# A change to a kernel

A Trainium2 kernel in raw Bass. Each change is traced through the code before it is run; then its result is given, and at the end why.

## The inputs

From the reference program:

~~~python
kernel_name = 'mk_decoder_postln_d1_seqx_r4_299f48'
~~~

The reference program's inputs, by name, type and shape:

~~~text
x: float32 [8, 512, 256]
ctx_1024: float32 [8, 64, 256]
L0_attn_ln_g: float32 [256]
L0_attn_ln_b: float32 [256]
L0_attn_W_in: float32 [1024, 256]
L0_attn_conv_w: float32 [512, 4]
L0_attn_conv_b: float32 [512]
L0_attn_W_x: float32 [48, 512]
L0_attn_W_dt: float32 [512, 16]
L0_attn_dt_bias: float32 [512]
L0_attn_A_log: float32 [512, 16]
L0_attn_D: float32 [512]
L0_attn_W_out: float32 [256, 512]
L0_xattn_Wq: float32 [256, 256]
L0_xattn_Wk: float32 [256, 256]
L0_xattn_Wv: float32 [256, 256]
L0_xattn_gru_wih: float32 [768, 256]
L0_xattn_gru_whh: float32 [768, 256]
L0_xattn_gru_bih: float32 [768]
L0_xattn_gru_bhh: float32 [768]
L0_xattn_slot_norm_w: float32 [256]
L0_xattn_input_norm_w: float32 [256]
L0_ffn_W_fc: float32 [1024, 256]
L0_ffn_W_proj: float32 [256, 1024]
~~~

## The kernel

This version passes the check below. Parts that the changes do not touch are left out, as marked.

~~~python
from contextlib import ExitStack
import numpy as np
import concourse.bass as bass
from concourse import mybir
F32 = mybir.dt.float32
BF16 = mybir.dt.bfloat16
ALU = mybir.AluOpType
ACT = mybir.ActivationFunctionType
AX = mybir.AxisListType
P = 128
BATCH, L, E = 8, 512, 256
DIN, NS, DTR, KC = 512, 16, 16, 4
M = 64
F = 4 * E
NI = 3
ET, DT, FT, TT = E // P, DIN // P, F // P, L // P
BC = 2 * NS
PAIRS = NS // 2
GROUPS = DT * PAIRS
LAG = 2
# ... lines 21 to 27 stand in the diff
    one, beta = np.float32(THRESHOLD), np.float32(BETA)
    def spikes(y):
        mem, n = np.float32(0.0), 0
        for _ in range(STEPS):
            mem = beta * mem + y - one * np.float32(mem > one)
            n += int(mem > one)
        return n
    points = []
    for n in range(STEPS):
        low, high = (int(np.float32(y).view(np.uint32)) for y in (0.0, 4.0))
        while high - low > 1:
            mid = (low + high) // 2
            low, high = (mid, high) if spikes(np.uint32(mid).view(np.float32)) <= n else (low, mid)
# ... lines 41 to 45 left out
for _name, _n in (("conv_w", DT * KC), ("conv_b", DT), ("dt_bias", DT), ("A_log", DT * NS), ("D", DT),
# ... lines 47 to 49 left out
NCOLS = _at
COUNTS = """
next_stat next_aggr next_ve next_rs next_norm next_full xnT_ready u_full pre_full upad_zero uacc_ready conv_step uth_ready u_ready
z_full zth_ready sz_ready sp_abs sp_exp sp_ln dt_ready dtu_ready da_zero yt_ready yback_full
bc_kept bc_out cb_in0 cb_in1 cb_in2 cb_in3 cb_in4 cb_in5 cb_in6 cb_in7 b_in0 b_in1 b_in2 da_ready mul_done scan_done hc_done hsum_done ypost_done yz_done
op_half op_full res_done post_stat post_aggr post_ve post_rs post_norm post_full hT_loaded
# ... lines 56 to 62 stand in the diff
    with ExitStack() as ctx:
        def sb(name, shape, dt=F32):
            return ctx.enter_context(nc.sbuf_tensor(name, shape, dt))
        def ps(name, shape):
            return ctx.enter_context(nc.psum_tensor(name, shape, F32))
        w_in = sb("w_in", [P, ET, 2 * DIN])
        w_x = sb("w_x", [P, DT, P])
        w_dt = sb("w_dt", [P, P])
        w_out = sb("w_out", [P, DT, E])
        whh = sb("whh", [P, ET, 3 * E])
        wvih = sb("wvih", [P, ET, 3 * E])
        mqk = sb("mqk", [P, ET, E])
        w_fc = sb("w_fc", [P, ET, F])
        w_pr = sb("w_pr", [P, FT, E])
        cols = sb("cols", [P, NCOLS])
        neg_a = sb("neg_a", [P, DT * NS])
        half_b = sb("half_b", [P, 6])
        half_d = sb("half_d", [P, DT])
        g_scale = sb("g_scale", [P, ET])
        ident = sb("ident", [P, P])
# ... lines 83 to 95 stand in the diff
        yv = reg_y
        xin = sb("xin", [P, TT, E])
        u2 = sb("u2", [P, DT, L])
        sz = sb("sz", [P, DT, L])
# ... lines 100 to 106 stand in the diff
        x2 = sb("x2", [P, TT, E])
        x2_old = sb("x2_old", [P, TT, E])
        x2T = sb("x2T", [P, ET, L])
        xs = sb("xs", [P, 4, 2 * L])
        tr, tz, zh, nn = (xs[:, j, :] for j in range(4))
        one_z = dtu[:, 0:2, :].rearrange("p c t -> p (c t)")
        y_sb = sb("y_sb", [P, 2 * L])[:]
        reg_m = sb("reg_m", [P, 4 * L])
        mem, acc = reg_m[:, 0:2 * L], reg_m[:, 2 * L:4 * L]
        hid = reg_m[:].rearrange("p (f t) -> p f t", t=L)
        xres = tr.rearrange("p (i e) -> p i e", e=E)
        cnt = sb("cnt", [P, 2 * L], BF16)[:]
        sc = sb("sc", [M, L])
        ex = sb("ex", [2 * M, L])
        sums = sb("sums", [2 * M, 2])
        rc = sb("rc", [P, TT])
        rt = sb("rt", [M, L])
        gT = sb("gT", [P, ET, M])
        pnT = sb("pnT", [P, ET, M])
        vw = sb("vw", [2 * M, 3 * P])
        ctxt = sb("ctxt", [M, E])
# ... lines 128 to 133 stand in the diff
        px = ps("px", [P, 2, L])
        g_banks = (px[:, 0, :], px[:, 1, :], pb[:, 3, :])
# ... lines 136 to 141 stand in the diff
        late_weights_in = ctx.enter_context(nc.semaphore("late_weights_in"))
        weights_in = ctx.enter_context(nc.semaphore("weights_in"))
        consts_done = ctx.enter_context(nc.semaphore("consts_done"))
        params_done = ctx.enter_context(nc.semaphore("params_done"))
        setup_full = ctx.enter_context(nc.semaphore("setup_full"))
        setup_copied = ctx.enter_context(nc.semaphore("setup_copied"))
        a_done = ctx.enter_context(nc.semaphore("a_done"))
        arrived = ctx.enter_context(nc.semaphore("arrived"))
        resumed = ctx.enter_context(nc.semaphore("resumed"))
        go = ctx.enter_context(nc.semaphore("go"))
        def col(name, j):
            return cols[:, COLS[name].start + j:COLS[name].start + j + 1]
# ... lines 154 to 156 left out
        wih = xs[:, 2:4, :].rearrange("p a t -> p (a t)")[:, 0:ET * 3 * E].rearrange("p (k n) -> p k n", k=ET)
        def pair(half, q):
            return bc_dram[half, 2 * q:2 * q + 2, :].rearrange("n t -> (n t)").partition_broadcast(P)
        def k_rows(w):
            return w.rearrange("(k p) n -> p k n", p=P)
        loads = [(cols, cols_d), (w_in, k_rows(w_inT)), (w_x, k_rows(w_xT)), (w_dt, w_dtT)]
# ... lines 163 to 169 stand in the diff
            eng.wait_ge(go, nxt)
            eng.sem_inc(resumed, 1)
        def iterations(eng, body):
            for i in range(3):
                body(i, True, i >= 1, i >= 2, False)
            with eng.Fori(3, BATCH) as i:
                body(i, True, True, True, True)
            for i in range(BATCH, BATCH + 3):
                body(i, False, i == BATCH, i <= BATCH + 1, True)
        SLOTS = GROUPS + LAG + 1
        SPIKE_AT = spike_points()
        SPIKE_OPS = STEPS + 1
        UPS = FT // 2
        def chunk_end(g):
# ... lines 184 to 234 stand in the diff
                        slot_step(*step, back=chunks_back(position) if mamba else 0, spikes=spikes, mamba=mamba)
                    else:
                        slot_step(*step, spikes=spikes, ffn=ffn, mamba=mamba)
        @block.sync
        def _(sp_):
            sp_.dma_start(xin[:], tokens(x, 0)).then_inc(first_x_in, 16)
# ... lines 241 to 250 left out
            def store_out(i):
                sp_.wait_ge(s["out_norm"], TT)
                sp_.dma_start(tokens(out, i - 3), acc.rearrange("p (i e) -> p i e", e=E)).then_inc(s["out_store"], 16)
            def body(i, mamba, slots, ffn, spikes):
                waits = []
                if mamba:
# ... lines 257 to 261 left out
                    sp_.wait_ge(s["bc_kept"], 1)
                    for half in range(2):
                        sp_.dma_start(bc_dram[half], xp[Q * half + DTR:Q * (half + 1), :]).then_inc(s["bc_out"], 16)
# ... lines 265 to 278 left out
                if mamba:
                    if slots:
                        sp_.wait_ge(s["h_done"], NI)
                    else:
                        sp_.wait_ge(s["scan_done"], GROUPS)
# ... lines 284 to 293 left out
        def _(pool):
# ... lines 295 to 301 left out
            def rstd(name):
                pool.wait_ge(s[f"{name}_ve"], 1)
                pool.tensor_tensor(stats[name][3][:], stats[name][2][:], mhalf[:], ALU.pow).then_inc(s[f"{name}_rs"], 1)
# ... lines 305 to 307 left out
            def slot_step(step, k=0, j=0, back=0, ffn=False, spikes=False, mamba=False):
                if (step, k) == ("ctx", 0):
                    pool.wait_ge(s["c_ve"], 1)
                    pool.tensor_tensor(small[:, 2:3], small[:, 1:2], mhalf[0:M, 0:1], ALU.pow).then_inc(s["c_rs"], 1)
                elif step == "keep":
                    pool.wait_ge(s["z_ready"], 2 * k + 1)
                    pool.tensor_tensor(zh, tz, hT[:].rearrange("p a t -> p (a t)"), ALU.mult).then_inc(s["zh_done"], 1)
                elif step == "cand":
                    pool.wait_ge(s["n_ready"], ET * (k + 1))
                    pool.wait_ge(s["z_ready"], 2 * k + 2)
                    pool.tensor_tensor(nn, nn, one_z, ALU.mult).then_inc(s["nz_done"], 1)
# ... lines 319 to 321 left out
                elif (step, k) == ("final", 1):
                    rstd("x2")
                elif step == "out_stats":
                    rstd("out")
                elif step == "next_stats":
                    rstd("next")
                elif step == "dt":
                    step_size(k)
            def step_size(c):
                pool.wait_ge(s["sp_ln"], c + 1)
# ... lines 332 to 338 stand in the diff
                    pool.wait_ge(s["conv_step"], (KC - 1) * DT)
                    pool.memset(d_a[:, :, :, 0:1], 0.0).then_inc(s["da_zero"], 1)
                    step_size(0)
                filler("dt")
                for g in range(SLOTS):
                    if mamba and g < GROUPS:
                        q = g % PAIRS
                        pool.wait_ge(s["scan_done"], g + 1)
                        pool.wait_ge(s[f"cb_in{q}"], 16)
                        pool.tensor_tensor(h[:, g % HR], h[:, g % HR], cb[:, 2 * q:2 * q + 2], ALU.mult).then_inc(s["hc_done"], 1)
                    if mamba and chunk_end(g) is not None:
                        c = chunk_end(g)
                        pool.wait_ge(s["ypost_done"], c + 1)
                        pool.tensor_tensor(yv[:, c], yv[:, c], sz[:, c], ALU.mult).then_inc(s["yz_done"], 1)
                    filler(g)
                if mamba:
                    pool.wait_ge(s["scan_done"], GROUPS)
# ... lines 356 to 360 left out
        def _(pe):
# ... lines 362 to 374 left out
            def next_transposes():
                pe.wait_ge(s["next_norm"], TT)
# ... lines 377 to 392 left out
            def slot_step(step, k=0, j=0, back=0, ffn=False, spikes=False, mamba=False):
# ... lines 394 to 436 left out
                elif step == "gate_h":
                    if j == 1 and k == 0 and mamba:
                        pe.wait_ge(s["sp_abs"], DT)
# ... lines 440 to 445 left out
                elif step == "gate_x":
                    if j == 0:
                        pe.wait_ge(s["an_done"], k + 1)
                    rows = slice((j % 2) * M, (j % 2 + 1) * M)
                    pe.matmul(gate_bank[j], vw[rows, (j // 2) * P:(j // 2 + 1) * P], ex[rows], start=False, stop=True).then_inc(s["x_full"], 1)
# ... lines 451 to 455 left out
                elif step == "cand_x":
                    if j == 0:
                        pe.wait_ge(s["v1_done"], ET * (k + 1))
                    rows = slice(j * M, (j + 1) * M)
                    pe.matmul(cand_bank[j], vw[rows, 2 * P:3 * P], ex[rows], start=False, stop=True, skip_group_check=True).then_inc(s["x_full"], 1)
                elif step == "up":
                    ffn_up(k, j, back, mamba)
                elif step == "down":
                    ffn_down(k, j, back, mamba)
                elif step == "final":
                    if k == 0:
                        pe.wait_ge(s["h_done"], NI)
                        for i2 in range(TT):
                            for e in range(ET):
                                o = (i2 % 2) * E + e * P
                                mm = pe.transpose(px[:, i2 // 2, o:o + P], hT[:, e, i2 * P:(i2 + 1) * P], ident[:])
                        mm.then_inc(s["x_full"], 1)
                    if k == 2:
                        pe.wait_ge(s["x2_norm"], TT)
                        for e in range(ET):
                            for i2 in range(TT):
                                mm = pe.transpose(px[:, e, i2 * P:(i2 + 1) * P], x2[:, i2, e * P:(e + 1) * P], ident[:])
                            mm.then_inc(s["x_full"], 1)
            def x_proj():
                pe.wait_ge(s["u_ready"], DT)
                for c in range(DT):
                    mm = pe.matmul(pb[:, 2, :], w_x[:, c], u2[:, c], start=(c == 0), stop=(c == DT - 1))
                mm.then_inc(s["pre_full"], 1)
            def dt_proj():
# ... lines 485 to 491 stand in the diff
                mm.then_inc(s["z_full"], 1)
            def out_proj(c):
                for i2 in range(TT):
                    mm = pe.matmul(pb[:, i2, 0:E], yv[:, c, i2 * P:(i2 + 1) * P], w_out[:, c], start=(c == 0), stop=(c == DT - 1))
                    if c == DT - 1:
# ... lines 497 to 499 left out
            def unit_start(half, name, j, back, mamba):
                reads = reads_before(half, name, j) if mamba else reads_before(half, name, j) - 1
                if reads > 0:
                    pe.wait_ge(s["unit_read"], reads)
                if back:
                    pe.wait_ge(s["ypost_done"], back)
            def ffn_up(half, j, back, mamba):
                unit_start(half, "up", j, back, mamba)
                f = half * UPS + j
                for e in range(ET):
                    mm = pe.matmul(unit_bank(half, "up", j, mamba), w_fc[:, e, f * P:(f + 1) * P], x2T[:, e], start=(e == 0), stop=(e == ET - 1))
                mm.then_inc(s["f_full"], 1)
            def ffn_down(half, i2, back, mamba):
                unit_start(half, "down", i2, back, mamba)
                pe.wait_ge(s["f_sq"], UPS * (half + 1))
                bank = unit_bank(half, "down", i2, mamba)
                for j in range(UPS):
                    mm = pe.matmul(bank[:, (i2 % 2) * E:(i2 % 2 + 1) * E], hid[:, j, i2 * P:(i2 + 1) * P], w_pr[:, half * UPS + j],
                                   start=(j == 0), stop=(j == UPS - 1))
                mm.then_inc(s["fd_full"], 1)
# ... lines 520 to 527 stand in the diff
                        mm = pe.matmul(py[:, cols_], h[:, g % HR, j, cols_], ident[:], is_transpose=True,
                                       start=(q == 0 and j == 0 and i2 == 0), stop=(q == PAIRS - 1 and j == 1), skip_group_check=True)
                mm.then_inc(s["hsum_done"], 1)
            def y_back(c, reads):
                if reads:
                    pe.wait_ge(s["unit_read"], reads)
                pe.wait_ge(s["yt_ready"], c + 1)
                for i2 in range(TT):
                    mm = pe.transpose(pc[:, i2 * P:(i2 + 1) * P], yv[:, c, i2 * P:(i2 + 1) * P], ident[:])
# ... lines 537 to 543 stand in the diff
                        z_proj(c)
                filler("z")
                filler("u")
                if mamba:
                    x_proj()
                filler("x")
                if mamba:
                    pe.wait_ge(s["sz_ready"], DT)
                    dt_proj()
                filler("dt")
                for g in range(SLOTS):
                    if mamba:
                        if chunk_end(g) is not None:
                            y_back(chunk_end(g), reads_before_slot(g) if ffn else 0)
                        if LAG <= g < GROUPS + LAG:
                            hsum(g - LAG)
                        if g == MERGE_SLOT and not slots:
                            merge_weights()
                    filler(g)
                if mamba:
                    pe.wait_ge(s["scan_done"], GROUPS)
                    pe.wait_ge(s["yz_done"], DT - 1)
                    for c in range(DT - 1):
                        out_proj(c)
                filler("end")
                if mamba:
                    pe.wait_ge(s["yz_done"], DT)
                    out_proj(DT - 1)
                if mamba:
                    next_transposes()
                    pe.wait_ge(s["res_done"], TT)
                    u_proj(0)
                    u_proj(1)
                    pe.wait_ge(s["post_norm"], TT)
# ... lines 578 to 588 left out
        def _(act):
            def merge_weights():
                act.wait_ge(setup_full, 1)
                act.activation(mqk[:], px[:, :, 0:E], ACT.Copy).then_inc(setup_copied, 1)
                for e1 in range(ET):
                    act.wait_ge(setup_full, 2 + e1)
                    act.activation(wvih[:, e1, :].rearrange("p (j n) -> p j n", n=384), px[:, :, 0:384], ACT.Copy).then_inc(setup_copied, 1)
            act.wait_ge(weights_in, 16 * len(loads))
            act.activation(neg_a[:], cols[:, COLS["A_log"]], ACT.Exp).then_inc(a_done, 1)
            def next_copies():
                for e in range(ET):
                    act.wait_ge(s["next_full"], e + 1)
                    act.activation(xnT[:, e], (pc, py)[e][:], ACT.Identity, scale=col("ln_g", e), bias=col("ln_b", e)).then_inc(s["xnT_ready"], 1)
            def u_copies(j):
                act.wait_ge(s["u_full"], j + 1)
                act.activation(upad[:, j, KC - 1:], pb[:, j, :], ACT.Copy)
                act.activation(u2[:, j], pb[:, j, :], ACT.Identity, scale=col("conv_w", j * KC + KC - 1),
                               bias=col("conv_b", j)).then_inc(s["uacc_ready"], 1)
            next_copies()
            act.wait_ge(s["upad_zero"], 1)
# ... lines 609 to 615 stand in the diff
                    if k == 1:
                        act.wait_ge(s["x_full"], 1)
                        for e in range(ET):
                            act.activation(pnT[:, e], px[:, 0, e * M:(e + 1) * M], ACT.Copy, scale=col("input_w", e)).then_inc(s["pnT_ready"], 1)
                    if k == 2:
                        act.wait_ge(s["x_full"], 2)
                        for e in range(ET):
                            act.activation(gT[:, e], px[:, 1, e * M:(e + 1) * M], ACT.Copy, scale=g_scale[:, e:e + 1]).then_inc(s["g_ready"], 1)
                    if k == 3:
                        for j in range(2):
                            act.wait_ge(s["x_full"], 3 + j)
                            act.activation(vw[j * M:(j + 1) * M], px[0:M, j, 0:384], ACT.Copy).then_inc(s["vw_ready"], 1)
                    return
                f0 = 4 + XR * k
                if step == "sq":
# ... lines 631 to 633 left out
                elif step == "norm":
# ... lines 635 to 637 left out
                    act.activation(rt[:], px[M:2 * M, 0, :], ACT.Ln, scale=1.0 / E, bias=rms_eps[M:2 * M, :]).then_inc(s["lnss_done"], 1)
                    act.wait_ge(s["lnss_done"], k + 1)
                    act.activation(rt[:], rt[:], ACT.Exp, scale=-0.5).then_inc(s["rsb_done"], 1)
                elif step == "score":
                    act.wait_ge(s["sc_done"], k + 1)
                    for half in (slice(0, M), slice(M, 2 * M)):
                        act.activation(ex[half], sc[:], ACT.Exp, bias=small[:, 4:5], accum_out=sums[half, 0:1]).then_inc(s["ex_done"], 1)
                elif step == "gate_x":
                    act.wait_ge(s["x_full"], f0 + 4 + j)
                    act.activation(xs[:, j // 2, (j % 2) * L:(j % 2 + 1) * L], gate_bank[j], ACT.Tanh, scale=0.5,
                                   bias=half_b[:, j:j + 1]).then_inc(s["trz_ready"], 1)
                elif step == "reset":
                    act.wait_ge(s["trz_ready"], 4 * k + 2)
                    act.activation(tr, tr, ACT.Copy, scale=0.5, bias=0.5).then_inc(s["r_ready"], 1)
                elif step == "keep":
                    act.wait_ge(s["trz_ready"], 4 * k + 4)
                    act.activation(one_z, tz, ACT.Copy, scale=-0.5, bias=0.5)
                    act.activation(tz, tz, ACT.Copy, scale=0.5, bias=0.5).then_inc(s["z_ready"], 2)
                elif step == "up":
                    if spikes and k == 0 and j == 0:
                        act.wait_ge(s["out_norm"], TT)
                    if spikes and k == 0 and j == 2:
                        act.wait_ge(s["out_store"], 16)
                    act.wait_ge(s["f_full"], UPS * k + j + 1)
                    act.activation(hid[:, j], unit_bank(k, step, j, mamba), ACT.Relu).then_inc(s["unit_read"], 1)
                    act.wait_ge(s["unit_read"], reads_before(k, "up", j) + 1)
                    act.activation(hid[:, j], hid[:, j], ACT.Square).then_inc(s["f_sq"], 1)
                elif step == "down" and k == 0 and j % 2:
                    act.wait_ge(s["fd_full"], j + 1)
                    act.activation(y_sb[:, (j // 2) * L:(j // 2 + 1) * L], unit_bank(k, step, j, mamba), ACT.Copy).then_inc(s["unit_read"], 1)
                elif step == "keep_x2":
# ... lines 669 to 675 stand in the diff
                    for c in range(1, DT):
                        act.activation(sp[:, c], sp[:, c], ACT.Ln, bias=1.0).then_inc(s["sp_ln"], 1)
                elif step == "cand":
                    for j in range(ET):
                        act.wait_ge(s["x_full"], f0 + 10 + j)
                        act.activation(nn[:, j * L:(j + 1) * L], cand_bank[j], ACT.Tanh,
                                       bias=col("bih", 4 + j)).then_inc(s["n_ready"], 1)
                elif step == "final" and k == 3:
                    for e in range(ET):
                        act.wait_ge(s["x_full"], 4 + XR * NI + 2 + e)
# ... lines 686 to 692 stand in the diff
                    act.activation(dtu[:, j], u2[:, j], ACT.Tanh, scale=0.5).then_inc(s["uth_ready"], 1)
# ... lines 694 to 703 stand in the diff
                    z_tanh(2)
                    u_tanh(0)
                    u_tanh(1)
                    z_tanh(3)
                filler("z")
                if mamba:
                    u_tanh(2)
                    u_tanh(3)
                filler("u")
                if mamba or slots:
# ... lines 714 to 720 stand in the diff
                    act.wait_ge(s["sp_abs"], 1)
# ... lines 722 to 729 stand in the diff
                    if g == 0:
# ... lines 731 to 740 stand in the diff
                        if g == 0:
                            decay(0)
                        if g + 1 < GROUPS:
                            decay(g + 1)
# ... lines 745 to 751 stand in the diff
                    filler(g)
                filler("end")
                if mamba:
                    next_copies()
                    act.wait_ge(s["upad_zero"], 1)
                    u_copies(0)
                    u_copies(1)
                    if slots:
                        act.wait_ge(s["x_full"], 4 + XR * NI + 1)
                    for e in range(ET):
                        act.wait_ge(s["post_full"], e + 1)
                        act.activation(hT[:, e], px[:, e, :], ACT.Copy).then_inc(s["hT_loaded"], 1)
# ... lines 764 to 768 left out
        def _(dve):
            def norm_stats(name, src):
                st, mv, var, _ = stats[name]
                for i2 in range(TT):
                    dve.bn_stats(st[:, i2], src[:, i2]).then_inc(s[f"{name}_stat"], 1)
                dve.wait_ge(s[f"{name}_stat"], TT)
                for i2 in range(TT):
                    dve.bn_aggr(mv[:, i2], st[:, i2]).then_inc(s[f"{name}_aggr"], 1)
                dve.wait_ge(s[f"{name}_aggr"], TT)
                dve.tensor_scalar(var[:], mv[:, :, 1], LN_EPS, None, ALU.add).then_inc(s[f"{name}_ve"], 1)
            def norm_apply(name, src, dst):
                _, mv, _, rstd = stats[name]
                dve.wait_ge(s[f"{name}_rs"], 1)
                for i2 in range(TT):
                    dve.tensor_scalar(dst[:, i2], src[:, i2], mv[:, i2, 0:1], rstd[:, i2:i2 + 1], ALU.subtract,
                                      ALU.mult).then_inc(s[f"{name}_norm"], 1)
            dve.wait_ge(first_x_in, 16)
            norm_stats("next", xin)
            norm_apply("next", xin, xn)
# ... lines 788 to 790 left out
            dve.tensor_scalar(neg_a[:], neg_a[:], -1.0, None, ALU.mult)
            dve.tensor_tensor(half_b[:], cols[:, COLS["bih"]], cols[:, COLS["bhh"]], ALU.add).then_inc(params_done, 1)
            dve.wait_ge(params_done, 1)
            dve.tensor_scalar(half_b[:], half_b[:], 0.5, None, ALU.mult)
            dve.tensor_scalar(half_d[:], cols[:, COLS["D"]], 0.5, None, ALU.mult)
            dve.tensor_scalar(g_scale[:], cols[:, COLS["slot_w"]], SCALE, None, ALU.mult)
            dve.tensor_scalar(w_x[:], w_x[:], 0.5, None, ALU.mult).then_inc(params_done, 1)
            dve.wait_ge(params_done, 2)
            dve.tensor_scalar(w_x[:, :, DTR:Q], w_x[:, :, DTR:Q], 0.5, None, ALU.mult)
            meet(dve, 1)
            def slot_step(step, k=0, j=0, back=0, ffn=False, spikes=False, mamba=False):
                if step == "spike":
                    spike(k)
# ... lines 804 to 811 stand in the diff
                elif step == "down" and k == 1 and j % 2:
                    half = y_sb[:, (j // 2) * L:(j // 2 + 1) * L]
                    dve.wait_ge(s["unit_read"], reads_before(k, step, j))
                    dve.wait_ge(s["fd_full"], TT + j + 1)
                    dve.tensor_tensor(half, half, unit_bank(k, step, j, mamba), ALU.add).then_inc(s["unit_read"], 1)
                elif step == "next_stats":
                    dve.wait_ge(s["xin_load"], 16)
                    norm_stats("next", xin)
                if step == "ctx":
                    if k == 0:
                        dve.wait_ge(s["c_sq"], 1)
                        dve.tensor_scalar(small[:, 1:2], small[:, 0:1], 1.0 / E, RMS_EPS, ALU.mult, ALU.add).then_inc(s["c_ve"], 1)
                    return
                f0 = 4 + XR * k
                if step == "score":
                    dve.wait_ge(s["rsb_done"], k + 1)
                    dve.tensor_tensor_reduce(out=sc[:], in0=px[0:M, 0, :], in1=rt[:], scale=1.0, scalar=-3.0e38, op0=ALU.mult, op1=ALU.max,
                                             accum_out=small[:, 3:4]).then_inc(s["mx_done"], 1)
                    dve.wait_ge(s["mx_done"], k + 1)
                    dve.tensor_scalar(small[:, 4:5], small[:, 3:4], -1.0, None, ALU.mult).then_inc(s["sc_done"], 1)
                elif step == "soft":
                    dve.wait_ge(s["ex_done"], 2 * (k + 1))
                    dve.reciprocal(sums[:, 1:2], sums[:, 0:1]).then_inc(s["rz_done"], 1)
                elif step == "recol":
                    dve.wait_ge(s["x_full"], f0 + 2)
                    dve.tensor_scalar(rc[:], px[:, 0, 0:TT], RMS_EPS, None, ALU.add).then_inc(s["cs_eps"], 1)
                    dve.wait_ge(s["cs_eps"], k + 1)
                    dve.reciprocal(rc[:], rc[:]).then_inc(s["rc_done"], 1)
                elif step == "renorm":
                    dve.wait_ge(s["x_full"], f0 + 3)
                    dve.scalar_tensor_tensor(ex[:], ex[:], sums[:, 1:2], px[:, 0, :], ALU.mult, ALU.mult).then_inc(s["an_done"], 1)
                elif step == "hold":
                    dve.wait_ge(s["r_ready"], k + 1)
                    for j2 in range(ET):
                        dve.wait_ge(s["x_full"], f0 + 8 + j2)
                        dve.scalar_tensor_tensor(cand_bank[j2], cand_bank[j2], col("bhh", 4 + j2), tr[:, j2 * L:(j2 + 1) * L], ALU.add,
                                                 ALU.mult).then_inc(s["v1_done"], 1)
                elif step == "final":
                    x2v = x2[:].rearrange("p i e -> p (i e)")
                    if k == 0:
                        if ffn:
                            dve.wait_ge(s["x2_kept"], 1)
# ... lines 854 to 858 left out
                    if k == 1:
                        norm_apply("x2", x2, x2)
            def spike(n):
                if n:
                    dve.wait_ge(s["spike"], n)
                if n == 0:
                    ins = dve.tensor_scalar(cnt, y_sb, SPIKE_AT[0], None, ALU.is_gt)
                elif n < STEPS:
                    ins = dve.scalar_tensor_tensor(cnt, y_sb, SPIKE_AT[n], cnt, ALU.is_gt, ALU.add)
                else:
                    dve.scalar_tensor_tensor(mem, cnt, 1.0 / STEPS, x2_old[:].rearrange("p i e -> p (i e)"), ALU.mult,
                                             ALU.add).then_inc(s["out_res"], 1)
# ... lines 871 to 880 stand in the diff
                filler("start")
                if mamba:
                    for c0 in (0, 2):
                        for t in range(KC - 1):
                            for c in (c0, c0 + 1):
                                if t:
                                    dve.wait_ge(s["conv_step"], 3 * c0 + 2 * t + c - c0 - 1)
                                dve.scalar_tensor_tensor(u2[:, c], upad[:, c, t:t + L], col("conv_w", c * KC + t), u2[:, c],
                                                         ALU.mult, ALU.add).then_inc(s["conv_step"], 1)
                filler("z")
                if mamba:
                    for c in range(DT):
                        dve.wait_ge(s["uth_ready"], c + 1)
                        dve.scalar_tensor_tensor(u2[:, c], dtu[:, c], 1.0, u2[:, c], ALU.add, ALU.mult).then_inc(s["u_ready"], 1)
                    for c in range(DT):
                        gate(c)
                filler("x")
                filler("dt")
                def step_input(c):
                    dve.wait_ge(s["dt_ready"], c + 1)
                    dve.tensor_tensor(pb[:, 0, :], dt[:, c], u2[:, c], ALU.mult).then_inc(s["dtu_ready"], 1)
                def mul(g):
                    c = g // PAIRS
                    dve.wait_ge(s[f"b_in{g % HB}"], 16 * (g // HB + 1))
                    if g % PAIRS == 0:
# ... lines 906 to 913 stand in the diff
                    dve.wait_ge(s["da_ready"], g + 1)
# ... lines 915 to 921 stand in the diff
                        if g == 0:
                            step_input(0)
# ... lines 924 to 929 stand in the diff
                            mul(g + 1)
                        if chunk_end(g) is not None:
                            c = chunk_end(g)
                            dve.wait_ge(s["yback_full"], c + 1)
                            dve.scalar_tensor_tensor(yv[:, c], u2[:, c], half_d[:, c:c + 1], pc[:], ALU.mult, ALU.add).then_inc(s["ypost_done"], 1)
                        if g == MERGE_SLOT and not slots:
                            dve.wait_ge(late_weights_in, 16 * len(late_loads))
                            dve.tensor_scalar(w_out[:], w_out[:], 0.5, None, ALU.mult)
                    filler(g)
                filler("end")
                if mamba:
                    dve.wait_ge(s["op_half"], 1)
                    norm_apply("next", xin, xn)
                    dve.wait_ge(s["xres_load"], 16)
                    for i2 in range(TT):
                        dve.wait_ge(s["op_full"], i2 + 1)
                        dve.scalar_tensor_tensor(xres[:, i2], xres[:, i2], 2.0, pb[:, i2, 0:E], ALU.mult, ALU.add).then_inc(s["res_done"], 1)
                    dve.wait_ge(s["res_done"], TT)
                    norm_stats("post", xres)
                filler("post")
                if mamba:
                    norm_apply("post", xres, x1)
                meet(dve, i + 2)
            iterations(dve, body)
def kernel(**inputs):
# ... lines 955 to 957 left out
    def rows(a, n):
# ... lines 959 to 985 left out
~~~

## The check

Each version is built for the chip and then run in the instruction-level simulator with its race detector on. The run must end, and the outputs must be finite and agree with the reference within bounds. A version can fail by a data race, a semaphore race, a deadlock, NaN or inf, wrong values, a read of memory that it has not written, or a refusal by the build. The simulator fills memory that was never written with NaN and refuses most reads of bytes that still belong to an earlier tile.

## Change 1, to the kernel above

~~~diff
--- before.py
+++ after.py
@@ -21,7 +21,8 @@
 SCALE = float(E) ** -0.5
 LN_EPS, RMS_EPS = 1e-5, 1e-6
 BETA, THRESHOLD, STEPS = 0.9, 1.0, 5
-HR = 3
+HR = 4
+DR = 3
 HB = 3
 Q = 32
 def spike_points():
@@ -56,7 +57,7 @@
 c_sq c_ve c_rs c_norm x_full pnT_ready g_ready vw_ready sq_ready lnss_done rsb_done mx_done sc_done ex_done
 rz_done cs_eps rc_done an_done trz_ready r_ready z_ready zh_done v1_done n_ready nz_done h_done
 xs_done x2_stat x2_aggr x2_ve x2_rs x2_norm x2T_ready
-f_full unit_read f_sq fd_full spike x2_kept out_res out_stat out_aggr out_ve out_rs out_norm
+f_full unit_read f_sq fd_full spike x2_kept out_res out_stat out_aggr out_ve out_rs out_shift out_norm
 xin_load xres_load ctx_load out_store
 """.split()
 def decoder_layer(nc, bc_dram, x, ctx_in, cols_d, w_inT, w_xT, w_dtT, w_outT, wq_d, wk_d, wv_d, wihT, whhT, w_fcT, w_prT, out):
@@ -83,13 +84,14 @@
         ones = sb("ones", [P, M])
         mhalf = sb("mhalf", [P, TT])
         rms_eps = sb("rms_eps", [P, 1])
-        reg_a = sb("reg_a", [P, 2060 + HR * 1024])
+        reg_a = sb("reg_a", [P, (DR + HR) * 1024])
         reg_y = sb("reg_y", [P, DT, L])
         upad = reg_a[:, 0:2060].rearrange("p (c t) -> p c t", c=DT)
-        d_a = reg_a[:, 0:2048].rearrange("p (s n t) -> p s n t", s=2, n=2)
-        h = reg_a[:, 2060:].rearrange("p (s n t) -> p s n t", s=HR, n=2)
-        h2 = reg_a[:, 2060:].rearrange("p (s t) -> p s t", s=HR)
-        d_a2 = reg_a[:, 0:2048].rearrange("p (s t) -> p s t", s=2)
+        d_a = reg_a[:, 0:DR * 1024].rearrange("p (s n t) -> p s n t", s=DR, n=2)
+        h = reg_a[:, DR * 1024:].rearrange("p (s n t) -> p s n t", s=HR, n=2)
+        h2 = reg_a[:, DR * 1024:].rearrange("p (s t) -> p s t", s=HR)
+        d_a2 = reg_a[:, 0:DR * 1024].rearrange("p (s t) -> p s t", s=DR)
+        xp = h2[:, HR - 1, 0:L]
         xn = reg_y[:, 0:2, :].rearrange("p a (b e) -> p (a b) e", e=E)
         xnT = reg_y[:, 2:4, :]
         sp = reg_y
@@ -100,7 +102,6 @@
         dt = sb("dt", [P, DT, L])
         dtu = sb("dtu", [P, DT, L])
         cb = sb("cb", [P, NS, L])
-        xp = sb("xp", [P, L])
         bb = sb("bb", [P, HB, 2, L])
         x1 = sb("x1", [P, TT, E])
         hT = sb("hT", [P, ET, L])
@@ -128,6 +129,7 @@
         small = sb("small", [M, 8])
         stats = {n: (sb(f"{n}_st", [P, TT, 6]), sb(f"{n}_mv", [P, TT, 2]), sb(f"{n}_var", [P, TT]),
                      sb(f"{n}_rstd", [P, TT])) for n in ("next", "post", "x2", "out")}
+        shift = sb("shift", [P, TT])
         pb = ps("pb", [P, 4, L])
         py = ps("py", [P, L])
         pc = ps("pc", [P, L])
@@ -136,6 +138,7 @@
         gate_bank = (g_banks[1], g_banks[2], g_banks[0], g_banks[1])
         cand_bank = (g_banks[2], g_banks[0])
         XR = 11
+        dt_banks = (pb[:, 0, :], pc[:], py[:], pb[:, 3, :])
         z_banks = (pc[:], py[:], pb[:, 0, :], pb[:, 1, :])
         s = {n: ctx.enter_context(nc.semaphore(n)) for n in COUNTS}
         first_x_in = ctx.enter_context(nc.semaphore("first_x_in"))
@@ -163,7 +166,9 @@
         late_loads = [(w_out, k_rows(w_outT)), (wq, k_rows(wq_d)), (wk, k_rows(wk_d)), (wv, k_rows(wv_d)),
                       (wih, k_rows(wihT)), (whh, k_rows(whhT)), (w_fc, k_rows(w_fcT)), (w_pr, k_rows(w_prT))]
         MERGE_SLOT = 10
-        STORE_AT = 11
+        STORE_AT = 7
+        ROUNDS_AT = (2, 11, 20)
+        UNITS_AT = (4, 8, 9, 11, 13, 17, 19, 20, 22, 24, 27, 28, 29, 30, 31, 32)
         block = ctx.enter_context(nc.Block())
         def meet(eng, nxt):
             eng.drain().then_inc(arrived, 1)
@@ -184,51 +189,64 @@
             c, r = divmod(g - LAG, PAIRS)
             return c - 1 if 1 <= c <= DT and r == 0 else None
         plan = {}
-        def place(position, *steps):
-            plan.setdefault(position, []).extend(steps)
-        def place_round(k, positions):
-            parts = ([("sq", k)], [("norm", k)], [("score", k)], [("gate_h", k, 0), ("gate_h", k, 1)], [("soft", k)], [("colsum", k)],
-                     [("recol", k)], [("spread", k)], [("renorm", k)], [("gate_x", k, 0), ("gate_x", k, 1), ("reset", k)],
-                     [("gate_h", k, 2), ("gate_h", k, 3)], [("gate_x", k, 2), ("gate_x", k, 3), ("keep", k), ("cand_h", k, 0)],
-                     [("cand_h", k, 1)], [("hold", k)], [("cand_x", k, 0), ("cand_x", k, 1)], [("cand", k)])
-            for position, part in zip(positions, parts):
-                place(position, *part)
+        ENGINES = ("pe", "act", "dve", "pool")
+        def place(position, *steps, on=ENGINES):
+            for engine in on:
+                plan.setdefault((engine, position), []).extend(steps)
+        def place_round(k, b):
+            for position, *steps in ((b + 1, ("norm", k), ("gate_h", k, 0)), (b + 3, ("colsum", k), ("gate_h", k, 1), ("spread", k)),
+                                     (b + 4, ("gate_x", k, 0), ("gate_x", k, 1), ("gate_h", k, 2)),
+                                     (b + 5, ("gate_h", k, 3), ("gate_x", k, 2), ("gate_x", k, 3), ("cand_h", k, 0)), (b + 6, ("cand_h", k, 1)),
+                                     (b + 7, ("cand_x", k, 0), ("cand_x", k, 1))):
+                place(position, *steps, on=("pe",))
+            for position, *steps in ((b, ("sq", k)), (b + 1, ("norm", k)), (b + 2, ("score", k)), (b + 4, ("gate_x", k, 0), ("gate_x", k, 1), ("reset", k)),
+                                     (b + 5, ("gate_x", k, 2), ("gate_x", k, 3)), (b + 6, ("keep", k)), (b + 7, ("cand", k))):
+                place(position, *steps, on=("act",))
+            for position, step in ((b + 1, ("score", k)), (("mid", b + 2), ("soft", k)), (b + 2, ("recol", k)), (("mid", b + 3), ("renorm", k)),
+                                   (("mid", b + 6), ("hold", k))):
+                place(position, step, on=("dve",))
+            for position, step in ((b + 5, ("keep", k)), (b + 6, ("cand", k))):
+                place(position, step, on=("pool",))
         place("start", ("ctx", 0), ("ctx_norm",))
-        place("z", ("ctx", 1), ("ctx", 2))
-        place("u", ("ctx", 3))
+        place(0, ("ctx", 1))
+        place(1, ("ctx", 2))
+        place(2, ("ctx", 3))
         for position, n in zip(("x", "x", "dt", "dt", "dt", "dt"), range(SPIKE_OPS)):
             place(position, ("spike", n))
         units = [(half, *unit) for half in range(2) for unit in [("up", f) for f in range(UPS)] + [("down", i2) for i2 in range(TT)]]
-        for position, (half, name, j) in zip((10, 11, 12, 13, 19, 19, 19, 20, 21, 23, 24, 25, 29, 30, 31, 31), units):
-            place(position, (name, half, j))
-        place_round(0, ('u', 'x', 'dt', 0, 0, 0, 1, 1, 2, 2, 3, 4, 5, 6, 6, 7))
-        place_round(1, (9, 9, 10, 10, 11, 11, 12, 12, 13, 13, 14, 15, 16, 17, 17, 18))
-        place_round(2, (20, 20, 21, 21, 22, 22, 23, 23, 24, 24, 25, 26, 27, 28, 28, 29))
+        place(0, ("rest",), on=("act",))
+        place(0, ("out_stats",))
+        place(2, ("out_shift",), on=("dve",))
+        place(3, ("out_norm",), on=("act",))
         place(1, ("sp_exp",))
         place(2, ("sp_ln",))
-        for position, c in zip((3, 6, 6), range(1, DT)):
-            place(position, ("dt", c))
-        place(4, ("out_stats",))
-        place(8, ("out_norm",))
-        place(26, ("keep_x2",))
-        place(27, ("next_stats",))
-        place(31, ("final", 0))
-        place(33, ("final", 1))
-        place("end", ("final", 2), ("final", 3))
-        SPIKE_STEPS = ("spike", "out_stats", "out_norm")
+        place(25, ("keep_x2",))
+        for position, (half, name, j) in zip(UNITS_AT, units):
+            place(position, (name, half, j))
+        for n, b in enumerate(ROUNDS_AT):
+            place_round(n, b)
+        for position, c in zip((3, 4, 5), range(1, DT)):
+            place(position, ("dt", c), on=("pool",))
+        place(15, ("next_stats",))
+        place(30, ("final", 0))
+        place(32, ("final", 1), on=("dve",))
+        place(31, ("final", 1), on=("pool",))
+        place(33, ("final", 2), on=("pe",))
+        place(34, ("final", 3), on=("act",))
+        SPIKE_STEPS = ("spike", "out_stats", "out_shift", "out_norm")
         FFN_STEPS = ("up", "down", "keep_x2")
-        MAMBA_STEPS = ("next_stats", "sp_exp", "sp_ln", "dt")
+        MAMBA_STEPS = ("next_stats", "sp_exp", "sp_ln", "dt", "rest")
         def reads_before(half, name, j):
             return half * (UPS + TT // 2) + (j if name == "up" else UPS + j // 2)
         def unit_bank(half, name, j, mamba):
             return py[:] if not mamba and reads_before(half, name, j) % 2 else pc[:]
         def reads_before_slot(g):
             return sum(step[0] == "up" or (step[0] == "down" and step[2] % 2 == 1)
-                       for position in range(g) for step in plan.get(position, ()))
+                       for position in range(g) for step in plan.get(("pe", position), ()))
         def chunks_back(g):
             return sum(chunk_end(position) is not None for position in range(g + 1))
-        def take(position, slot_step, mamba, slots, ffn, spikes):
-            for step in plan.get(position, ()):
+        def take(engine, position, slot_step, mamba, slots, ffn, spikes):
+            for step in plan.get((engine, position), ()):
                 kind = step[0]
                 if (spikes if kind in SPIKE_STEPS else ffn if kind in FFN_STEPS else mamba if kind in MAMBA_STEPS else slots):
                     if kind in ("up", "down"):
@@ -332,7 +350,7 @@
                 pool.tensor_tensor(dt[:, c], dt[:, c], sp[:, c], ALU.add).then_inc(s["dt_ready"], 1)
             def body(i, mamba, slots, ffn, spikes):
                 def filler(position):
-                    take(position, slot_step, mamba, slots, ffn, spikes)
+                    take("pool", position, slot_step, mamba, slots, ffn, spikes)
                 for position in ("start", "z", "u", "x"):
                     filler(position)
                 if mamba:
@@ -485,7 +503,7 @@
                 pe.wait_ge(s["bc_kept"], 1)
                 for c in range(DT):
                     rows = slice(Q * c, Q * c + DTR)
-                    pe.matmul(pb[:, c, :], w_dt[rows, :], xp[rows, :], start=True, stop=True).then_inc(s["pre_full"], 1)
+                    pe.matmul(dt_banks[c], w_dt[rows, :], xp[rows, :], start=True, stop=True).then_inc(s["pre_full"], 1)
             def z_proj(c):
                 for e in range(ET):
                     mm = pe.matmul(z_banks[c], w_in[:, e, (DT + c) * P:(DT + c + 1) * P], xnT[:, e], start=(e == 0), stop=(e == ET - 1))
@@ -520,8 +538,11 @@
             def hsum(g):
                 c, q = g // PAIRS, g % PAIRS
                 pe.wait_ge(s["hc_done"], g + 1)
-                if q == 0 and c:
-                    pe.wait_ge(s["yt_ready"], c)
+                if q == 0:
+                    if c:
+                        pe.wait_ge(s["yt_ready"], c)
+                    else:
+                        pe.wait_ge(s["sp_abs"], 3)
                 for j in range(2):
                     for i2 in range(TT):
                         cols_ = slice(i2 * P, (i2 + 1) * P)
@@ -537,7 +558,7 @@
                 mm.then_inc(s["yback_full"], 1)
             def body(i, mamba, slots, ffn, spikes):
                 def filler(position):
-                    take(position, slot_step, mamba, slots, ffn, spikes)
+                    take("pe", position, slot_step, mamba, slots, ffn, spikes)
                 filler("start")
                 if mamba:
                     for c in range(DT):
@@ -609,7 +630,15 @@
             for j in range(DT):
                 u_copies(j)
             meet(act, 1)
+            def softplus_parts(c):
+                act.wait_ge(s["pre_full"], 2 + c)
+                act.activation(dt[:, c], dt_banks[c], ACT.Relu, bias=col("dt_bias", c))
+                act.activation(sp[:, c], dt_banks[c], ACT.Abs, bias=col("dt_bias", c)).then_inc(s["sp_abs"], 1)
             def slot_step(step, k=0, j=0, back=0, ffn=False, spikes=False, mamba=False):
+                if step == "rest":
+                    softplus_parts(2)
+                    softplus_parts(3)
+                    return
                 if step == "ctx":
                     if k == 0:
                         act.activation(sc[:, 0:E], ctxt[:], ACT.Square, accum_out=small[:, 0:1]).then_inc(s["c_sq"], 1)
@@ -669,7 +698,13 @@
                     if spikes:
                         act.wait_ge(s["out_res"], 1)
                     act.activation(x2_old[:], x2[:], ACT.Copy).then_inc(s["x2_kept"], 1)
+                elif step == "out_norm":
+                    act.wait_ge(s["out_shift"], 1)
+                    for i2 in range(TT):
+                        act.activation(acc.rearrange("p (i e) -> p i e", e=E)[:, i2], mem.rearrange("p (i e) -> p i e", e=E)[:, i2], ACT.Identity,
+                                       scale=stats["out"][3][:, i2:i2 + 1], bias=shift[:, i2:i2 + 1]).then_inc(s["out_norm"], 1)
                 elif step == "sp_exp":
+                    act.wait_ge(s["sp_abs"], DT)
                     act.activation(sp[:, 1:], sp[:, 1:], ACT.Exp, scale=-1.0).then_inc(s["sp_exp"], 1)
                 elif step == "sp_ln":
                     act.wait_ge(s["sp_exp"], 2)
@@ -686,7 +721,7 @@
                         act.activation(x2T[:, e], px[:, e, :], ACT.Copy).then_inc(s["x2T_ready"], 1)
             def body(i, mamba, slots, ffn, spikes):
                 def filler(position):
-                    take(position, slot_step, mamba, slots, ffn, spikes)
+                    take("act", position, slot_step, mamba, slots, ffn, spikes)
                 filler("start")
                 def u_tanh(j):
                     act.wait_ge(s["conv_step"], 6 * (j // 2) + 5 + j % 2)
@@ -694,10 +729,6 @@
                 def z_tanh(j):
                     act.wait_ge(s["z_full"], j + 1)
                     act.activation(sz[:, j], z_banks[j], ACT.Tanh, scale=0.5).then_inc(s["zth_ready"], 1)
-                def softplus_parts(c):
-                    act.wait_ge(s["pre_full"], 2 + c)
-                    act.activation(dt[:, c], pb[:, c, :], ACT.Relu, bias=col("dt_bias", c))
-                    act.activation(sp[:, c], pb[:, c, :], ACT.Abs, bias=col("dt_bias", c)).then_inc(s["sp_abs"], 1)
                 if mamba:
                     z_tanh(0)
                     z_tanh(1)
@@ -714,7 +745,7 @@
                     act.preload_act_table_set(LN_EXP)
                 if mamba:
                     act.wait_ge(s["pre_full"], 1)
-                    act.activation(xp[:], pb[:, 2, :], ACT.Copy).then_inc(s["bc_kept"], 1)
+                    act.activation(xp, pb[:, 2, :], ACT.Copy).then_inc(s["bc_kept"], 1)
                 filler("x")
                 if mamba:
                     softplus_parts(0)
@@ -722,8 +753,7 @@
                     act.activation(sp[:, 0], sp[:, 0], ACT.Exp, scale=-1.0).then_inc(s["sp_exp"], 1)
                     act.wait_ge(s["sp_exp"], 1)
                     act.activation(sp[:, 0], sp[:, 0], ACT.Ln, bias=1.0).then_inc(s["sp_ln"], 1)
-                    for c in range(1, DT):
-                        softplus_parts(c)
+                    softplus_parts(1)
                 filler("dt")
                 def decay(g):
                     c, n = g // PAIRS, 2 * (g % PAIRS)
@@ -731,10 +761,10 @@
                         act.wait_ge(s["da_zero"], 1)
                     if g % PAIRS == 0:
                         act.wait_ge(s["dt_ready"], c + 1)
-                    if g >= 2:
-                        act.wait_ge(s["scan_done"], g - 1)
+                    if g >= DR:
+                        act.wait_ge(s["scan_done"], g - DR + 1)
                     for j in range(2):
-                        ins = act.activation(d_a[:, g % 2, j, 1:], dt[:, c, 1:], ACT.Exp, scale=neg_a[:, c * NS + n + j:c * NS + n + j + 1])
+                        ins = act.activation(d_a[:, g % DR, j, 1:], dt[:, c, 1:], ACT.Exp, scale=neg_a[:, c * NS + n + j:c * NS + n + j + 1])
                     ins.then_inc(s["da_ready"], 1)
                 for g in range(SLOTS):
                     if mamba:
@@ -745,7 +775,7 @@
                         if g > LAG and (g - LAG) % PAIRS == PAIRS - 1:
                             c = (g - LAG) // PAIRS
                             act.wait_ge(s["hsum_done"], PAIRS * (c + 1))
-                            act.wait_ge(s["dt_ready"], DT)
+                            act.wait_ge(s["dt_ready"], c + 1)
                             act.activation(yv[:, c], py[:], ACT.Copy).then_inc(s["yt_ready"], 1)
                         if g == MERGE_SLOT and not slots:
                             merge_weights()
@@ -804,8 +834,9 @@
                 elif step == "out_stats":
                     dve.wait_ge(s["out_res"], 1)
                     norm_stats("out", memv)
-                elif step == "out_norm":
-                    norm_apply("out", memv, accv)
+                elif step == "out_shift":
+                    dve.wait_ge(s["out_rs"], 1)
+                    dve.scalar_tensor_tensor(shift[:], stats["out"][1][:, :, 0], -1.0, stats["out"][3][:], ALU.mult, ALU.mult).then_inc(s["out_shift"], 1)
                 elif step == "ctx_norm":
                     dve.wait_ge(s["c_rs"], 1)
                     dve.tensor_scalar(ctxt[:], ctxt[:], small[:, 2:3], None, ALU.mult).then_inc(s["c_norm"], 1)
@@ -871,10 +902,9 @@
                     return
                 ins.then_inc(s["spike"], 1)
             memv = mem.rearrange("p (i e) -> p i e", e=E)
-            accv = acc.rearrange("p (i e) -> p i e", e=E)
             def body(i, mamba, slots, ffn, spikes):
                 def filler(position):
-                    take(position, slot_step, mamba, slots, ffn, spikes)
+                    take("dve", position, slot_step, mamba, slots, ffn, spikes)
                 def gate(c):
                     dve.wait_ge(s["zth_ready"], c + 1)
                     dve.scalar_tensor_tensor(sz[:, c], sz[:, c], 1.0, z_banks[c], ALU.add, ALU.mult).then_inc(s["sz_ready"], 1)
@@ -906,8 +936,6 @@
                         dve.wait_ge(s["dtu_ready"], c + 1)
                     if g:
                         dve.wait_ge(s["scan_done"], g)
-                    else:
-                        dve.wait_ge(s["sp_abs"], 3)
                     dve.tensor_tensor(pb[:, 1:3, :], bb[:, g % HB], pb[:, 0:1, :].to_broadcast([P, 2, L]),
                                       ALU.mult).then_inc(s["mul_done"], 1)
                 def scan(g):
@@ -915,7 +943,7 @@
                     dve.wait_ge(s["mul_done"], g + 1)
                     if g >= HR:
                         dve.wait_ge(s["hsum_done"], g - HR + 1)
-                    dve.tensor_tensor_scan(h2[:, g % HR], d_a2[:, g % 2], pb[:, 1:3, :].rearrange("p a t -> p (a t)"), 0.0,
+                    dve.tensor_tensor_scan(h2[:, g % HR], d_a2[:, g % DR], pb[:, 1:3, :].rearrange("p a t -> p (a t)"), 0.0,
                                            ALU.mult, ALU.add).then_inc(s["scan_done"], 1)
                 for g in range(SLOTS):
                     if mamba:
@@ -924,6 +952,8 @@
                             mul(0)
                         if g < GROUPS:
                             scan(g)
+                    filler(("mid", g))
+                    if mamba:
                         if g < GROUPS - PAIRS and g % PAIRS == PAIRS - 1:
                             step_input(g // PAIRS + 1)
                         if g + 1 < GROUPS:
~~~

### Trace

1. Diff inventory.
- Constants: `HR` 3→4, new `DR = 3`, new semaphore `out_shift`.
- `reg_a` becomes 7×1024 floats. `d_a` takes 3 slots at 0:3072, `h` takes 4 slots from 3072, and `xp` becomes `h2[:, 3, 0:L]`. New `shift` [P,4].
- `dt_banks = (pb0, pc, py, pb3)`; `STORE_AT` 11→7.
- `plan` is keyed by (engine, position). Rounds start at 2, 11 and 20, with DVE "mid" positions. Units, ctx, out, next and final steps move.
- PE: `dt_proj` banks, and `hsum(0)` waits `sp_abs` 3.
- ACT: the `rest` step, `out_norm`, a wait in `sp_exp`, decay modulo DR, and `dt_ready` wait c+1.
- DVE: `out_shift`, `mul(0)` loses its `sp_abs` wait, scan reads `g % DR`, and mid filler is added.

2. Space. Growth is 28672-20528 = 8144 B, less 2048 for `xp`, plus 16 for `shift`: +6112 B. Floats per partition:
- weights (w_in through w_pr) 11392; ident, ones, neg_a and small constants about 273; cols about 112;
- reg_a 7168, reg_y 2048, xin 1024, u2/sz/dt/dtu 8192, cb 8192, bb 3072;
- x1, hT, x2, x2_old, x2T 5120; xs 4096; y_sb 1024; reg_m 2048; cnt 512;
- sc, ex, rt 1536; gT, pnT 256; vw 384; ctxt 256; sums, rc, small 14; stats and shift 164.

The sum is about 56883, or 227532 B, against 229376 (224 KiB): about 1.8 KB free before padding. The older total, about 221.4 KB, already exceeded 208 KiB, so the descriptor scratch is evidently not charged in full. NCOLS is on left-out lines. It fits, narrowly.

3. Does scan(3) overwrite `xp` while `dt_proj` reads it? Scan(3) has no `hsum_done` wait, since 3 < HR. It waits `da_ready` 4. ACT issues decay(0), decay(1), then filler(0) with `rest`, which waits `pre_full` 5; decay(3) follows in slot 2. `pre_full` 5 is the fourth dt matmul, so PE's reads are over. The `bc_dram` stores also read `xp`; every `mul` waits `b_in`, loaded from `bc_dram`. The wait in between is left out but was already needed for DRAM. The next iteration's `xp` write follows ACT's `hsum_done` 32 and the meet. Rows are all written by the 128-partition copy.

4. Decay ring: decay(3) uses slot 0 and waits `scan_done` 1; decay(17) uses slot 2 and waits 15, scan 14 having used slot 2; decay(31) waits 29, scan 28. Scan(4) waits `hsum_done` 1, scan(31) waits 28. Both rings are exact. `upad` (0:2060) now overlaps d_a slot 2 in 12 floats: decay(0) waits `da_zero`, whose memset waits `conv_step` 12, all conv reads. Columns 0 of all three slots are set.

5. PSUM. pb0: written by dt c=0, read by `softplus_parts(0)` before `dt_ready` 1, which `step_input(0)` needs. `mul(0)` without `sp_abs` writes pb1 and pb2: pb1 was last z bank 3, read by `gate(3)` on DVE after `zth_ready` 4; pb2 was copied to `xp` before `bc_kept`, and dt no longer writes either. py holds dt c=2, and `hsum(0)` waits `sp_abs` 3. pc holds dt c=1. The first FFN unit in pc is at slot 4 with `reads` 0 and `back` 0; does anything guard it? PE already passed `sp_abs` 3 in slot 2, which covers part 1. pb3 holds dt c=3; `gate_h` j=1,k=0 waits `sp_abs` 4.

6. `yv[:, c]` overwrites `sp[:, c]` after `dt_ready` c+1. Pool's `step_size(c)` is the reader of exactly that slice and its last add raises it. Slices above c are untouched.

7. x_full order on PE per round: norm +1, colsum +2, spread +3, gate_x +4..+7, cand_h +8,+9, cand_x +10,+11. The new list keeps that order, matching `f0+2`, `f0+3`, `f0+4+j`, `f0+8+j2`, `f0+10+j`.

8. Deadlock by position skew, round at b.
- DVE recol at b+2 waits colsum on PE at b+3. PE needs `hsum(b+1)`, so `hc_done` b+2 and scan(b+1), already done.
- Spread then needs recol, and DVE mid(b+3) renorm needs spread: a chain.
- Pool keep at b+5 waits ACT keep at b+6. For b=11 ACT slot 17 first waits `hsum_done` 16; that needs `hc_done` 16, which pool gave in slot 15.
- Pool cand at b+6 waits ACT at b+7. For b=2, ACT slot 9 waits `hsum_done` 8, needing hc 8, given in slot 7. For b=11, PE slot 18 needs `yt_ready` 2, `unit_read` 5 and hc 17, all available.
- For b=20, PE's unit at 27 waits `ypost_done` 3, produced by DVE slot 26 after hold, which needs `cand_h` 1 in PE slot 26. No circle.

9. Units in pc. Slots 4, 8, 9, 11 are up; 13, 17, 19, 20 down; 22, 24, 27, 28 up; 29–32 down. `y_back` at 10 waits 3 reads, at 18 waits 5, at 26 waits 8, at 34 waits 12. No half-finished down pair straddles a `y_back`: 13/17 lie before 18. Unit 11 waits `ypost_done` 1. Hid half 1 at 22 follows ACT's `fd_full` 4 at slot 20.

10. Out path. DVE out_res, then stats at 0, pool `out_rs`, `shift = (mean * -1) * rstd`, then ACT `rstd*mem + shift`: algebraically the old norm. Scale and bias are [P,1] SBUF operands. `out_norm` rises by 4 on ACT only. ACT's up 0 waits 4 before touching `mem`; up 2 at slot 9 waits `out_store`, issued around sync step 7. That loop's waits are left out, yet no later ACT slot appears needed. Removing `accv` leaves no printed user.

11. Final. PE at 30 waits `h_done` 3, pool having finished cand at 26. DVE 30, pool 31, DVE 32, PE 33, ACT 34 form a forward chain. x2T is rewritten at 34, after the last up at 28. `keep_x2` at 25 precedes x2's rewrite at 30.

12. `next_stats` at 15 waits `xin_load`, whose issue is on left-out sync lines. If it came late in the b loop it could stall, but the printed lines show no such thing. Ctx at 0, 1, 2 precedes ACT sq at 2 and PE norm at 3, so px is free by then. Non-mamba iterations run the same relative order with no scans.

13. Weighing: no printed line yields a fault. The riskiest new access is scan(3) over `xp`, closed by `rest` waiting `pre_full` 5 before decay(3). Remaining doubt is the narrow SBUF total and the hidden sync and PE waits. The forecast is a pass.

Verdict before the run: it passes the check (chance of passing: 77 in 100).

### Result

The version passed the check. It also gave the right result on a Trainium2 chip.

## Why change 1 passed

A near version deadlocked:

~~~text
DeadlockException: Deadlock detected!
simulate(): machine quiescent with 51 timeline(s) still parked — deadlock:
  core 0 I-2515: parked on SemWait { wait: SyncWait { sync_type: semaphore, id: 143, ant_name: Some("ypost_done"), wait_mode: sem_ge_imm, wait_value: Some(3), wait_reg: None }, receive_overhead_ns: 29 }
  core 0 I-313: parked on SemWait { wait: SyncWait { sync_type: semaphore, id: 139, ant_name: Some("mul_done"), wait_mode: sem_ge_imm, wait_value: Some(28), wait_reg: None }, receive_overhead_ns: 0 }
[cut]
~~~

From that version to this one:

~~~diff
--- before.py
+++ after.py
@@ -169,5 +169,5 @@
         STORE_AT = 7
         ROUNDS_AT = (2, 11, 20)
-        UNITS_AT = (4, 9, 10, 11, 13, 18, 19, 20, 22, 26, 27, 28, 29, 30, 31, 32)
+        UNITS_AT = (4, 8, 9, 11, 13, 17, 19, 20, 22, 24, 27, 28, 29, 30, 31, 32)
         block = ctx.enter_context(nc.Block())
         def meet(eng, nxt):
~~~

The fragile place is slot 26, and `UNITS_AT` keeps it clear. Round 2 starts at 20, so PE issues `cand_h` 1 in slot 26. DVE runs `hold` at `("mid", 26)`, which waits for both `cand_h` results. Only afterwards does DVE issue `mul(27)` and the write that raises `ypost_done` to 3.

The near version also put an up unit at 26. The code places units before `place_round`, so PE meets that unit before `cand_h` 1. `chunks_back(26)` is 3, so the unit waits `ypost_done` 3. DVE can raise that only after `hold`, and `hold` needs the `cand_h` queued behind the unit: a cycle.

The message's `ypost_done` wait of 3 fits that PE unit, and equally the pool's `yz_done` multiply in slot 26, which waits for the same value; the line does not say which. The `mul_done` wait of 28 fits `mul(27)` never issuing; its waiter is likely a left-out bb load. The other 49 parked timelines are not named.

Here the units sit at 24 and 27. At 24 the wait is only 2. At 27, `cand_h` 1 has already been issued. The deciding rule: each engine's stream is in order, and a wait blocks everything behind it.

The near version's down units 13 and 18 also straddled `y_back(1)`, which writes pc before slot 18's filler. Using 17 removes that; the effect is not run.

The trace in hindsight. The forecast was right. Step 8 decided it: unit 27 waits `ypost_done` 3, produced in DVE slot 26 after `hold`, which needs `cand_h` 1 from PE slot 26, "No circle". Step 9 rightly kept the 13/17 pair before `y_back` at 18; the read counts 3, 5, 8 and 12 recount correctly.



Step 13 ranked scan(3) over `xp` as riskiest; the near run points to slot 26 instead. The result settles the SBUF doubt of step 2, which rested on an estimated NCOLS. It also settles the left-out sync waits that steps 3, 10 and 12 leaned on, at least for completing with right values.

To carry over. When work is re-placed in per-engine slots, check each unit whose wait is met late in another engine's slot against what is queued behind it, especially a mid-slot step on that engine. Also check that no half-filled PSUM bank spans another writer.
